# A change to a kernel

A Trainium2 kernel in raw Bass. Each change is traced through the code before it is run; then its result is given, and at the end why.

## The inputs

From the reference program:

~~~python
kernel_name = 'mk_gnn_preln_d2_gnn_r64_a2e471'
~~~

The reference program's inputs, by name, type and shape:

~~~text
x: float32 [100000, 128]
src: int32 [50000]
dst: int32 [50000]
edge_attr_20: float32 [50000, 20]
edge_weight: float32 [50000]
L0_gnn_W_l: float32 [128, 128]
L0_gnn_b_l: float32 [128]
L0_gnn_W_r: float32 [128, 128]
L0_gnn_b_r: float32 [128]
L0_gnn_att: float32 [4, 32]
L0_gnn_bias: float32 [128]
L1_gnn_W_in2f: float32 [128, 128]
L1_gnn_Wf1: float32 [20, 128]
L1_gnn_bf1: float32 [128]
L1_gnn_Wf2: float32 [128, 128]
L1_gnn_bf2: float32 [128]
L1_gnn_Wo1: float32 [128, 128]
L1_gnn_bo1: float32 [128]
L1_gnn_Wo2: float32 [128, 128]
L1_gnn_bo2: float32 [128]
~~~

## The kernel

This version passes the check below. Parts that the changes do not touch are left out, as marked.

~~~python
from contextlib import ExitStack
import concourse.bass as bass
from concourse import mybir
P = 128
F = 128
HEADS = 4
HC = F // HEADS
TILES = 4
C = TILES * P
J = 16
GROUP = J * P
QUADS = J // 4
J_ACT = J - 2
RX = 4
RN = 2
# ... lines 16 to 19 left out
EARLY = (1, 1)
DEPTH = 24
# ... lines 22 to 24 left out
LAG = 12
LEAD = 4
# ... lines 27 to 33 stand in the diff
ACT = mybir.ActivationFunctionType
F32 = mybir.dt.float32
BF16 = mybir.dt.bfloat16
I32 = mybir.dt.int32
def turn(k, u):
    return k + u // 2 + 1
def gnn(nc, x, src, dst, edge_attr, edge_weight, W_l, b_l, W_r, b_r, att, bias,
        W_in, Wf1, bf1, Wf2, bf2, Wo1, bo1, Wo2, bo2, out):
    N = x.shape[0]
    E = src.shape[0]
    RBF = edge_attr.shape[1]
    NC = -(-E // C)
    NC += NC % 2
    NG = -(-N // GROUP)
    FULL = E // C
    REST = E - FULL * C
    assert NG == NC // 2 and NC % PACK == 0
    assert REST and NC == FULL + 1 and NC < P and NC >= 6 and NG >= 4
    x1_dram = nc.dram_tensor("x1_dram", (N, F), F32).ap()
# ... lines 53 to 63 left out
    stage_dram = nc.dram_tensor("stage_dram", (STAGED, 2, P, TILES * F), F32).ap()
    with ExitStack() as ctx:
# ... lines 66 to 73 left out
        bank = [ctx.enter_context(nc.psum_tensor(f"bank{i}", [P, 512], F32)) for i in range(8)]
# ... lines 75 to 107 left out
                     "sum": sb(f"{name}_sum{i}", [P, n]),
# ... lines 109 to 119 left out
        with ExitStack() as place:
# ... lines 121 to 123 left out
            d_x = [at(f"d_x{i}", [P, J * F]) for i in range(RX)]
            d_n = [at(f"d_n{i}", [P, J * F]) for i in range(RN)]
            d_x1 = [at(f"d_x1{i}", [P, J * F]) for i in range(RN)]
# ... lines 127 to 134 left out
        a_gate = sb("a_gate", [P, C])
        a_pv = sb("a_pv", [P, C])
        a_o = two("a_o", [P, C])
        a_xo = [sb(f"a_xo{i}", [P, TILES * F]) for i in range(4)]
# ... lines 139 to 213 left out
        a_xd = [sb(f"a_xd{i}", [P, TILES * F]) for i in range(9)]
# ... lines 215 to 219 left out
        pool_step = sem("pool_step"); sync_step = sem("sync_step")
# ... lines 221 to 224 left out
        xd_loaded = sems("xd_loaded", RX); x1_stored = sems("x1_stored", RN)
# ... lines 226 to 231 left out
        cleared = sem("cleared"); early_scattered = sems("early_scattered"); end_stored = sems("end_stored")
# ... lines 233 to 243 left out
        weighted = sem("weighted"); sum_scan = sem("sum_scan"); out_turned = sem("out_turned")
        x1_ready = sem("x1_ready")
        b_x_ld = sems("b_x_ld"); b_fa_ld = sems("b_fa_ld"); b_goes_ld = sems("b_goes_ld"); b_w_ld = sems("b_w_ld")
        b_src_ld = sems("b_src_ld"); sidx_ld = sems("sidx_ld"); b_col_ld = sems("b_col_ld")
        x1_scattered = sems("x1_scattered"); added = sems("added")
# ... lines 249 to 259 left out
        f_x1_ld = sems("f_x1_ld", RX); f_sum_ld = sems("f_sum_ld", RX); out_stored = sems("out_stored", RN)
# ... lines 261 to 265 left out
        in_slot = [len(range(i, NG, RN)) for i in range(RN)]
        HALF = NC // 2
# ... lines 268 to 276 stand in the diff
            start = g * GROUP if not isinstance(g, int) or g < NG - 1 else N - GROUP
            return a[bass.ds(start, GROUP), :].rearrange("(p j) f -> p (j f)", p=P)
        block = ctx.enter_context(nc.Block())
        @block.sync
        def _(sp):
# ... lines 282 to 289 stand in the diff
            const(cols[:, 5:6], bo1.rearrange("(f o) -> f o", o=1), load_first)
            for n, a in enumerate((b_l, bias, bo2)):
# ... lines 292 to 298 left out
            for n, a in enumerate((b_l, b_r)):
                const(cols[:, 1 + n:2 + n], a.rearrange("(f o) -> f o", o=1))
# ... lines 301 to 316 stand in the diff
            sp.wait_ge(store_setup, 144)
            sp.wait_ge(index_ready, 3)
            sum_flat = sum_dram.rearrange("n f -> (n f)")
            def clear(k):
                if isinstance(k, int) and k == NG - 1:
# ... lines 322 to 325 left out
            def pack_rows(b):
                s = b % 2
                if b >= 2:
                    sp.wait_ge(rows_dve, by_dve(b - 2, "dec"))
                    sp.sem_inc(sync_step, 1)
# ... lines 331 to 334 left out
            def step_a(t):
                if t % PACK == 2 and t < NC:
                    pack_rows(t // PACK)
                c = t - LAG + 1
                if 0 <= c < NC:
                    if c >= 2:
                        sp.wait_ge(weighted, c - 1)
                        sp.sem_inc(sync_step, 1)
                    if c % PACK == 0:
                        sp.wait_ge(rows_dve, by_dve(c // PACK, "beta"))
                        sp.sem_inc(sync_step, 1)
                        sp.dma_start(beta_dram[c // PACK, :, :], p_beta[:, :]).then_inc(beta_stored, 16)
                        sp.wait_ge(beta_stored, 16 * (c // PACK + 1))
                        sp.sem_inc(sync_step, 1)
# ... lines 349 to 352 left out
                c = t - LAG - 1
                if 0 <= c < NC:
                    sp.wait_ge(x1_ready, c + 1)
                    if c >= 2:
                        sp.wait_ge(end_stored[c % 2], 16 * (c // 2))
                    sp.sem_inc(sync_step, 1)
                    sp.dma_start(x1_end_dram[c:c + 1, :, :].rearrange("o p f -> (o p) f"),
                                 a_xo[c % 4][:, :]).then_inc(end_stored[c % 2], 16)
                if t % 2 and t < NC:
                    clear(t // 2)
                if t + DEPTH - LAG - 2 in staged:
                    g = t + DEPTH - LAG - 2
                    i = staged.index(g)
                    if i:
                        sp.wait_ge(stage_loaded, 32 * i)
                        sp.sem_inc(sync_step, 1)
                    for sent in (weighted, x1_ready):
                        sp.wait_ge(sent, g - DEPTH + 1)
                        sp.sem_inc(sync_step, 1)
# ... lines 372 to 378 stand in the diff
            sp.dma_start(whole[:, :], whole_dram.rearrange("n o -> o n").broadcast_to([PR, NC])).then_inc(whole_loaded, 16)
            for t in range(NC + LAG + 2):
# ... lines 381 to 389 stand in the diff
                    sp.wait_ge(b_y_ready, t - 1)
                    sp.sem_inc(sync_step, 1)
                    sp.wait_ge(b_masked, t - 1)
                    sp.sem_inc(sync_step, 1)
                    sp.wait_ge(b_xo_ready, t - 1)
# ... lines 395 to 402 stand in the diff
                    sp.wait_ge(b_fa_turned, t - 1)
# ... lines 404 to 414 stand in the diff
                sp.dma_start(b_goes[s][:, :], goes_dram[bass.ds(NC - 1 - t, 1), :].broadcast_to([P, C])).then_inc(b_goes_ld[s], 16)
                sp.dma_start(b_w[s][:, :], weight_dram[bass.ds(NC - 1 - t, 1), :].broadcast_to([P, C])).then_inc(b_w_ld[s], 16)
                if t0 >= 2:
                    sp.wait_ge(b_at_ready, t - 1)
                    sp.sem_inc(sync_step, 1)
                sp.dma_start(b_src[s][:, :], src_dram[bass.ds(NC - 1 - t, 1), :].broadcast_to([P, C])).then_inc(b_src_ld[s], 16)
                sp.dma_start(b_col[s][:, :], columns[:, bass.ds(8 * (NC - 1 - t), 8)]).then_inc(b_col_ld[s], 16)
# ... lines 422 to 434 stand in the diff
                sp.dma_start(d_x[slot][:, :], node_rows(x1_dram, g)).then_inc(f_x1_ld[slot], 16)
            def step_f(g, slot, more=True):
                if more or g + RX < NG:
                    sp.wait_ge(f_turned, QUADS * g + QUADS)
                    load_sums(g + RX, slot)
                if not isinstance(g, int) or PRE <= g + RX - 1 < NG:
                    load_x1(g + RX - 1, (slot - 1) % RX)
                sp.wait_ge(f_out, QUADS * g + QUADS)
                sp.dma_start(node_rows(out, g), d_x1[slot % RN][:, :]).then_inc(out_stored[slot % RN], 16)
            sp.wait_ge(b_sum_ready, NC)
            for g in range(PRE):
                sp.dma_start(f_pre[g][:, :], node_rows(x1_dram, g)).then_inc(f_x1_ld[g // BATCH], 16)
            for s in range(2):
                sp.wait_ge(added[s], 64 * HALF)
# ... lines 449 to 452 left out
            with sp.Fori(PRE // RX, ROUNDS) as m:
                for i in range(RX):
                    step_f(m * RX + i, i)
            for g in range(ROUNDS * RX, NG):
                if g == NG - 1:
                    sp.wait_ge(out_stored[(g - 1) % RN], 16 * in_slot[(g - 1) % RN])
                step_f(g, g % RX, more=False)
            for i in range(RN):
                sp.wait_ge(out_stored[i], 16 * in_slot[i])
        @block.gpsimd
        def _(pool):
# ... lines 464 to 508 left out
            pool.sem_inc(pool_step, 1)
            pool.dma_start(weight_dram, weight_f[0:NC, :]).then_inc(store_setup, 16)
            pool.wait_ge(keep_ready, 5)
            pool.sem_inc(pool_step, 1)
# ... lines 513 to 522 left out
            def gather_src(t, h):
                if h == 0:
                    if t >= GSEM:
                        pool.wait_ge(gathered[t % GSEM], landed(t - GSEM))
                        pool.sem_inc(pool_step, 1)
                    if t >= DEPTH:
                        pool.wait_ge(weighted, t - DEPTH + 1)
                        pool.sem_inc(pool_step, 1)
                for j in (2 * h, 2 * h + 1):
                    pool.indirect_dma_start(a_xs[t % DEPTH][:, j * F:(j + 1) * F], None, x, column(t, j)).then_inc(gathered[t % GSEM], 16)
            def gather_dst(t, h):
                if h == 0 and t >= DEPTH:
                    pool.wait_ge(x1_ready, t - DEPTH + 1)
                    pool.sem_inc(pool_step, 1)
                for j in (2 * h, 2 * h + 1):
                    pool.indirect_dma_start(a_xd[t % DEPTH][:, j * F:(j + 1) * F], None, x, column(t, TILES + j)).then_inc(gathered[t % GSEM], 16)
            def early_scatters(t):
# ... lines 540 to 548 stand in the diff
                slot = DEPTH - 1 - i % SPARE
                if j == 0 and i >= SPARE:
                    pool.wait_ge(stage_stored, 32 * (i - SPARE + 1))
                    pool.sem_inc(pool_step, 1)
                for rows, n in ((a_xs, 0), (a_xd, TILES)):
# ... lines 554 to 556 left out
            def store_stage(i):
# ... lines 558 to 560 left out
                pool.sem_inc(pool_step, 1)
                for n, rows in enumerate((a_xs, a_xd)):
                    pool.dma_start(stage_dram[i, n, :, :], rows[DEPTH - 1 - i % SPARE][:, :]).then_inc(stage_stored, 16)
# ... lines 564 to 577 stand in the diff
            for t in range(FIRST, DEPTH):
                for h in range(2):
                    gather_src(t, h)
                    gather_dst(t, h)
            rest = [(gather, t, h) for t in range(DEPTH, NC) if t not in staged for gather in (gather_src, gather_dst) for h in range(2)]
            done = 0
            for t in range(NC):
                early_scatters(t)
                until = min(len(rest), -(-len(rest) * (t + 1) // (NC - LAG - 6)))
                for gather, g, h in rest[done:until]:
                    gather(g, h)
                done = max(done, until)
            pool.wait_ge(cleared, 16 * NG)
            def scatters(k, u):
                s = u % 2
                pool.wait_ge(sidx_ld[s], 16 * turn(k, u))
                pool.wait_ge(b_xo_ready, 2 * k + u + 1)
                pool.sem_inc(pool_step, 1)
                for j in range(EARLY[1 - s], TILES):
                    pool.indirect_dma_start(x1_dram, bass.IndirectOffsetOnAxis(ap=sidx[s][:, j:j + 1], axis=0),
                                            b_xo[s][:, j * F:(j + 1) * F], None,
                                            bounds_check=bound, oob_is_err=False).then_inc(x1_scattered[s], 16)
            def adds(k, u, first=False):
                s = u % 2
                pool.wait_ge(b_at_ready, 2 * k + u + 1)
                pool.wait_ge(b_sum_ready, 2 * k + u + 1)
                if not first:
                    pool.wait_ge(added[1 - s], 64 * turn(k, u - 1))
                pool.sem_inc(pool_step, 1)
# ... lines 607 to 617 stand in the diff
            for u in range(2):
                adds(HALF, u - 2)
        def statistics(dve, st, n, six_done, sumdif_done, sq_done, var_done, at, count):
            dve.wait_ge(six_done, count)
            dve.tensor_tensor(st["sum"][:, 0:n], st["six"][:, 0:n, 1], st["six"][:, 0:n, 4], ALU.add)
            dve.tensor_tensor(st["sq"][:, 0:n], st["six"][:, 0:n, 2], st["six"][:, 0:n, 5], ALU.add)
# ... lines 624 to 628 left out
            dve.tensor_tensor(st["var"][:, 0:n], st["sq"][:, 0:n], st["sq2"][:, 0:n], ALU.add).then_inc(var_done, 1)
# ... lines 630 to 634 left out
        def shifts(dve, st, n, rstd_done, shift_done, count):
            dve.wait_ge(rstd_done, count)
            dve.scalar_tensor_tensor(out=st["shift"][:, 0:n], in0=st["sum"][:, 0:n], scalar=-0.5, in1=st["rstd"][:, 0:n],
# ... lines 638 to 640 left out
        def _(dve):
# ... lines 642 to 646 left out
            def output_bias():
                dve.wait_ge(load_first, 16 * N_FIRST)
                dve.wait_ge(pool_setup, 2)
                dve.tensor_scalar(bo1_all[:, :], ident[:, :], 0.0, cols[:, 5:6], ALU.mult, ALU.add)
                dve.tensor_scalar(cols[:, 6:7], cols[:, 5:6], -1.0, None, ALU.mult).then_inc(weights_ready, 1)
                dve.wait_ge(index_turned, 1)
                for j in range(TILES):
                    dve.tensor_tensor(bo_row[:, j * F:(j + 1) * F], bo2_all[:, :], bank[7][:, 0:F], ALU.add)
# ... lines 655 to 668 left out
            def edge_lists():
# ... lines 670 to 675 left out
                dve.scalar_tensor_tensor(out=scatter_f[:, :], in0=goes_f[:, :], scalar=float(SKIP), in1=rawf[:, 1, :],
                                         op0=ALU.mult, op1=ALU.add).then_inc(keep_ready, 1)
# ... lines 678 to 685 left out
            def edge_weights():
# ... lines 687 to 691 left out
                dve.tensor_tensor(wlr[:, :], wl[:, :], wr[:, :], ALU.add)
# ... lines 693 to 702 left out
                dve.tensor_reduce(p_own0[:, 0:HEADS], parts_of.rearrange("p c h -> p h c"), mybir.AxisListType.X, ALU.add)
                link(dve.tensor_reduce(p_own0[:, 8:8 + PACK], parts_of, mybir.AxisListType.X, ALU.add))
# ... lines 705 to 707 left out
                dve.tensor_tensor(cols[:, 3:4], cols[:, 1:2], cols[:, 2:3], ALU.add).then_inc(weights_ready, 1)
            def index_columns():
# ... lines 710 to 721 left out
                for j in range(TILES):
                    last = dve.tensor_scalar(columns[:, :].rearrange("p (c i) -> p i c", i=8)[:, 4 + j, :],
                                             columns[:, :].rearrange("p (c i) -> p i c", i=8)[:, j, :],
                                             -1.0, dump[:, j:j + 1], ALU.mult, ALU.add)
# ... lines 726 to 732 stand in the diff
                    last.then_inc(d_six, 1)
# ... lines 734 to 740 stand in the diff
                if not (isinstance(g, int) and g < 2):
                    dve.wait_ge(d_norm_act, QUADS * (g - 1))
                    dve.wait_ge(d_norm_dve, g - 1)
                statistics(dve, stat_d[slot % 2], J, d_six, d_sumdif, d_sq, d_var, g, g + 1)
            def step_d(g, slot, m, front=True, back=True, back2=True, ahead=True):
# ... lines 746 to 748 left out
                if front:
# ... lines 750 to 753 left out
                if front:
                    dve.wait_ge(d_shift, g + 1)
                    if not (isinstance(g, int) and g < RN):
                        dve.wait_ge(d_turned, QUADS * (g - 1))
                    for j in range(J_ACT, J):
                        last = dve.tensor_scalar(d_n[slot % RN][:, j * F:(j + 1) * F], d_x[slot][:, j * F:(j + 1) * F],
                                                 st["rstd"][:, j:j + 1], st["shift"][:, j:j + 1], ALU.mult, ALU.add)
                    last.then_inc(d_norm_dve, 1)
                if ahead:
                    sums_d(g + 1, *after, 0)
                if back:
                    x1_d(g - 1, *before, 0)
                if ahead:
                    sums_d(g + 1, *after, 1)
                if back:
                    x1_d(g - 1, *before, 1)
                if ahead:
                    statistics_d(g + 1, after[0])
                if back:
                    x1_d(g - 1, *before, 2)
# ... lines 774 to 780 stand in the diff
            with dve.Fori(1, 1 + ROUNDS) as m:
                for i in range(RX):
                    step_d(m * RX + i, i, m)
            for g in range((1 + ROUNDS) * RX, NG + 1):
                step_d(g, g % RX, g // RX, front=g < NG, ahead=g < NG - 1)
            x1_d(NG - 1, (NG - 1) % RX, (NG - 1) // RX, 3)
# ... lines 787 to 789 left out
            def sums_a(t):
# ... lines 791 to 796 left out
                for j in range(TILES):
                    dve.bn_stats(st["six"][:, n + j, :], a_xs[t % DEPTH][:, j * F:(j + 1) * F])
                for j in range(TILES):
                    last = dve.bn_stats(st["six"][:, n + TILES + j, :], a_xd[t % DEPTH][:, j * F:(j + 1) * F])
                if t % 2:
                    last.then_inc(six, 1)
            def tails(b):
# ... lines 804 to 806 left out
                row(dve.tensor_tensor(p_tail[:, 0:C], p_score[:, :], p_last[b % 2][:, 0:C], ALU.add), b, 1)
                row(dve.tensor_reduce(p_col[:, 0:1], p_tail[:, :], mybir.AxisListType.X, ALU.max), b, 2)
                dve.tensor_scalar(p_col[:, 1:2], p_col[:, 0:1], -1.0, None, ALU.mult).then_inc(rows_dve, 1)
            def tail_sums(b):
                dve.wait_ge(rows_act, by_act(b, "tail"))
                dve.tensor_reduce(p_col[:, 2:3], p_tail[:, :], mybir.AxisListType.X, ALU.add).then_inc(rows_dve, 1)
            def tail_logs(b):
                dve.wait_ge(rows_act, by_act(b, "log"))
                row(dve.tensor_tensor(p_col[:, 4:5], p_col[:, 3:4], p_col[:, 0:1], ALU.add), b, 5)
# ... lines 816 to 831 left out
            def carry_den(b):
                dve.wait_ge(rows_act, by_act(b, "ratio"))
                row(dve.tensor_tensor(p_own[:, 0:PACK], p_exp[:, 0:PACK], whole[:, PACK * b:PACK * b + PACK], ALU.mult), b, 10)
                dve.tensor_tensor_scan(p_den[:, 0:PACK], p_own[:, 0:PACK], p_exp[:, 8:8 + PACK], 1.0, ALU.mult, ALU.add).then_inc(rows_dve, 1)
# ... lines 836 to 844 left out
            def run_den(b):
# ... lines 846 to 850 left out
                dve.tensor_tensor_scan(p_run[:, 0:C], p_dec[:, :], p_tail[:, 0:C], 0.0, ALU.mult, ALU.add).then_inc(rows_dve, 1)
# ... lines 852 to 857 left out
            def step_a(t):
                c = t - LAG
                back = 0 <= c < NC
                front = t < NC
# ... lines 862 to 864 left out
                if front:
# ... lines 866 to 869 left out
                    dve.tensor_tensor(a_dif[:, :], a_hd[t % (LAG + 1)][:, :], bank[0][:, :], ALU.subtract).then_inc(differed, 1)
# ... lines 871 to 878 left out
                if front:
# ... lines 880 to 882 left out
                    dve.scalar_tensor_tensor(out=a_u[:, :], in0=bank[2][:, :], scalar=cols[:, 3:4], in1=a_xs[t % DEPTH][:, :],
                                             op0=ALU.add, op1=ALU.max).then_inc(edge_max, 1)
                if back:
# ... lines 886 to 901 stand in the diff
                    carry_max(b)
                if packed and phase == 2:
# ... lines 904 to 907 left out
                if t + LEAD < NC:
                    sums_a(t + LEAD)
# ... lines 910 to 921 stand in the diff
            for t in range(LEAD):
                sums_a(t)
                if t % 2:
# ... lines 925 to 936 stand in the diff
                last = dve.memset(padded[:, :, RBF:RBF + 1], 1.0)
            last.then_inc(ones_set, 1)
            def sums_b(k, u, t0):
                s = u % 2
                dve.wait_ge(b_x_ld[s], 32 * turn(k, u))
                if t0 >= 2:
# ... lines 943 to 949 left out
            def mask_b(k, u):
# ... lines 951 to 956 left out
                dve.scalar_tensor_tensor(out=st["shift"][:, 0:TILES], in0=st["sum"][:, 0:TILES], scalar=-0.5, in1=st["sq"][:, 0:TILES],
                                         op0=ALU.mult, op1=ALU.mult).then_inc(b_shift, 1)
            def step_b(k, u, t0, ahead=True, front=True, mid=True, back=True):
# ... lines 960 to 962 left out
                if mid:
                    dve.wait_ge(b_hf, t)
                    dve.wait_ge(b_goes_ld[o], 16 * turn(k, u - 1))
                    dve.tensor_tensor_scan(b_fill[o][:, ::-1], b_goes[o][:, ::-1], bank[3][:, ::-1],
                                           0.0 if t0 == 1 else b_fill[s][:, 0:1], ALU.mult, ALU.add).then_inc(b_fill_ready, 1)
                    dve.wait_ge(b_filter, t)
                    dve.wait_ge(b_w_ld[o], 16 * turn(k, u - 1))
                    dve.scalar_tensor_tensor(out=b_t[:, :], in0=bank[4][:, :], scalar=cols[:, 4:5], in1=b_w[o][:, :],
                                             op0=ALU.add, op1=ALU.mult).then_inc(b_t_ready, 1)
# ... lines 972 to 978 left out
                if front:
                    dve.wait_ge(b_ln_done, t + 1)
                    dve.scalar_tensor_tensor(out=b_s1[:, :], in0=bank[1][:, :], scalar=0.0, in1=b_ln[:, :],
                                             op0=ALU.max, op1=ALU.add).then_inc(b_s1_ready, 1)
# ... lines 983 to 987 left out
                if back:
# ... lines 989 to 992 left out
                    if t0 >= 4:
                        dve.wait_ge(added[s], 64 * turn(k, u - 4))
                    dve.tensor_tensor(b_at[s][:, :], b_dup[:, :], b_col[s][:, 0:TILES], ALU.add).then_inc(b_at_ready, 1)
                if mid:
                    dve.wait_ge(b_src_ld[o], 16 * turn(k, u - 1))
                    dve.wait_ge(b_col_ld[o], 16 * turn(k, u - 1))
# ... lines 999 to 1023 left out
            def f_ssp(c, q, c0):
# ... lines 1025 to 1027 left out
                dve.scalar_tensor_tensor(out=f_ssp_out[q][:, :], in0=bank[q][:, :], scalar=cols[:, 6:7],
                                         in1=f_ln_out[q % 2][:, :], op0=ALU.max, op1=ALU.add).then_inc(f_s, 1)
            def f_rows(c, q, slot, m, c0):
# ... lines 1031 to 1038 left out
                if q == 0 and c0 >= QUADS * RN:
                    dve.wait_ge(out_stored[slot % RN], 16 * (RX // RN * m + slot // RN))
                dve.tensor_tensor(d_x1[slot % RN][:, q * 512:(q + 1) * 512], bank[4 + q][:, :],
                                  rows[:, q * 512:(q + 1) * 512], ALU.add).then_inc(f_out, 1)
# ... lines 1043 to 1059 left out
        def _(act):
# ... lines 1061 to 1106 left out
            def step_a(t):
                front = t < NC
                ahead = t + 1 < NC
# ... lines 1110 to 1112 left out
                if front:
                    act.wait_ge(turned_dst, t + 1)
                    if t >= LAG + 1:
                        act.wait_ge(based, t - LAG)
                    act.activation(a_hd[t % (LAG + 1)][:, :], bank[1][:, :], ACT.Relu).then_inc(h_dst, 1)
# ... lines 1118 to 1120 left out
                if packed and phase == 1:
                    act.wait_ge(rows_dve, by_dve(b, "sum"))
# ... lines 1123 to 1135 left out
                if ahead:
                    norms_src(t + 1)
                if front:
# ... lines 1139 to 1143 left out
                    act.activation(a_xs[t % DEPTH][:, :], bank[3][:, :], ACT.Copy).then_inc(v_copied, 1)
# ... lines 1145 to 1158 left out
                if ahead:
                    norms_dst(t + 1)
            act.wait_ge(weights_ready, 2)
# ... lines 1162 to 1168 stand in the diff
                step_a(t)
            def softplus(z, ab, ex, ln, z_done, abs_done, exp_done, ln_done, count, bias=0.0, between=lambda: None):
                act.wait_ge(z_done, count)
                act.activation(ab[:, :], z[:, :], ACT.Abs, bias=bias).then_inc(abs_done, 1)
                between()
                act.wait_ge(abs_done, count)
# ... lines 1175 to 1187 stand in the diff
                    act.wait_ge(b_turned, t)
                for j in range(TILES):
# ... lines 1190 to 1196 stand in the diff
                if front:
                    act.wait_ge(b_fa_turned, t + 1)
                    if t0 >= 1:
                        act.wait_ge(b_z1, t)
                    act.activation(b_f[:, :], bank[0][:, 0:P], ACT.Copy).then_inc(b_f_ready, 1)
                    act.wait_ge(b_turned, t + 1)
                    if t0 >= 1:
                        act.wait_ge(b_hf, t)
                    act.activation(b_h[:, :], bank[2][:, :], ACT.Copy).then_inc(b_h_ready, 1)
                    if t0 >= 1:
                        act.wait_ge(b_s1_ready, t)
                    softplus(bank[1], b_abs, b_exp, b_ln, b_z1, b_abs_done, b_exp_done, b_ln_done, t + 1)
                if mid:
                    act.wait_ge(b_msg_turned, t)
                    if t0 >= 3:
                        act.wait_ge(b_summed, t - 2)
                    act.activation(b_rows[o][:, 0, :], bank[5][:, :], ACT.Copy).then_inc(b_part1, 1)
                if ahead:
                    inverse_deviation(act, stat_e[o], TILES, b_var, b_logv, b_rstd, t + 2)
                if mid:
                    act.wait_ge(b_rest1, t)
                    act.activation(b_rows[o][:, 1, :], b_rest[:, :], ACT.Copy).then_inc(b_part2, 1)
                if back:
                    act.wait_ge(b_summed, t - 1)
                    if t0 >= 4:
# ... lines 1222 to 1234 stand in the diff
            step_b(HALF - 1, 1, 5, ahead=False)
            step_b(HALF, 0, 4, ahead=False, front=False)
            step_b(HALF, 1, 5, ahead=False, front=False, mid=False)
# ... lines 1238 to 1240 left out
            def f_network(c, q, c0, ahead=True):
                act.wait_ge(f_abs, c + 1)
                act.activation(f_exp_out[q % 2][:, :], f_abs_out[q % 2][:, :], ACT.Exp, scale=-1.0).then_inc(f_exp, 1)
                if ahead:
# ... lines 1245 to 1252 left out
            with act.Fori(1, NG - 1) as g:
                for q in range(QUADS):
                    f_network(QUADS * g + q, q, QUADS + q)
            for q in range(QUADS):
                f_network(QUADS * (NG - 1) + q, q, QUADS + q, ahead=q < QUADS - 1)
        @block.tensor
        def _(pe):
# ... lines 1260 to 1265 left out
            def output_bias():
# ... lines 1267 to 1274 left out
            def turn_lists():
                pe.wait_ge(keep_ready, 3)
                turn_list(0, bank[4])
                turn_list(1, bank[5])
            def turn_last_list():
                pe.wait_ge(index_ready, 1)
                turn_list(2, bank[4])
            def d_turn(g, slot, q):
# ... lines 1283 to 1286 left out
                if not (isinstance(c, int) and c < QUADS):
                    pe.wait_ge(d_relu, c - 3)
                turn_tiles(bank[q], d_n[slot % RN][:, q * 512:(q + 1) * 512]).then_inc(d_turned, 1)
            def d_multiply(g, q):
                c = QUADS * g + q
                to = bank[6 + q % 2]
                if not (isinstance(c, int) and c < 2):
# ... lines 1294 to 1300 left out
            def step_d(g, slot, front=True, back=True):
                for q in range(QUADS):
                    if back:
                        d_multiply(g - 1, q)
                    if front:
                        d_turn(g, slot, q)
            for g in range(RX):
# ... lines 1308 to 1316 stand in the diff
            for g in range((1 + ROUNDS) * RX, NG + 1):
                step_d(g, g % RX, front=g < NG)
# ... lines 1319 to 1326 left out
            def step_a(t):
                front = t < NC
                ahead = t + 1 < NC
                c = t - LAG
                back = 0 <= c < NC
                if back:
                    hd = a_hd[c % (LAG + 1)]
                    to = bank[6 + c % 2]
                    if c >= 2:
                        pe.wait_ge(x1_ready, c - 1)
# ... lines 1337 to 1340 left out
                if front:
                    hd = a_hd[t % (LAG + 1)]
# ... lines 1343 to 1348 left out
                if ahead:
# ... lines 1350 to 1367 left out
                if back:
                    pe.wait_ge(sum_scan, c + 1)
# ... lines 1370 to 1372 left out
                    last.then_inc(out_turned, 1)
# ... lines 1374 to 1377 left out
            def step_b(k, u, t0, front=True, mid=True, back=True):
                s = u % 2
                t = 2 * k + u
                if front:
                    pe.wait_ge(b_fa_ld[s], 16 * turn(k, u))
# ... lines 1383 to 1488 left out
~~~

## The check

Each version is built for the chip and then run in the instruction-level simulator with its race detector on. The run must end, and the outputs must be finite and agree with the reference within bounds. A version can fail by a data race, a semaphore race, a deadlock, NaN or inf, wrong values, a read of memory that it has not written, or a refusal by the build. The simulator fills memory that was never written with NaN and refuses most reads of bytes that still belong to an earlier tile.

## Change 1, to the kernel above

~~~diff
--- before.py
+++ after.py
@@ -27,7 +27,9 @@
 FAR = 1e30
 BY_DVE = {"max": 3, "sum": 4, "own": 6, "dif": 9, "den": 11, "q": 17, "dec": 18, "scan": 19, "beta": 20}
 BY_ACT = {"score": 1, "tail": 2, "log": 3, "ratio": 4, "lse": 5, "down": 6, "abs": 7, "decayed": 8, "up": 9, "den_log": 10, "rec": 11}
-STAGED = 18
+STAGED = 21
+WHOLE = 18
+RUNS = 1
 FIRST = 18
 SPARE = DEPTH - FIRST
 ALU = mybir.AluOpType
@@ -268,9 +270,16 @@
         bound = N - 1
         ROUNDS = (NG - 1 - RX) // RX
         BATCH = PRE // RX
+        assert WHOLE % 2 == 0 and WHOLE >= 6
         assert J == 4 * TILES and PRE % RX == 0 and PRE + RX < ROUNDS * RX
+        def early_of(c):
+            return TILES if c >= NC - WHOLE else EARLY[c % 2]
+        def early_upto(c):
+            return sum(early_of(i) for i in range(c % 2, c + 1, 2))
         def early(s):
             return EARLY[s] * F
+        def scatters_of(k, u, later):
+            return 2 * k + u >= WHOLE if isinstance(k, int) else later
         def late(s):
             return 16 * (TILES - EARLY[1 - s])
         def node_rows(a, g):
@@ -282,8 +291,7 @@
             def const(tile, a, loaded=load_const):
                 sp.dma_start(tile, a).then_inc(loaded, 16)
             def load(g, slot):
-                for q in range(QUADS):
-                    sp.dma_start(d_x[slot][:, q * 512:(q + 1) * 512], node_rows(x, g)[:, q * 512:(q + 1) * 512]).then_inc(xd_loaded[slot], 16)
+                sp.dma_start(d_x[slot][:, :], node_rows(x, g)).then_inc(xd_loaded[slot], 16)
             load(0, 0)
             const(wl[:, :], W_l, load_first)
             const(wo2[:, :], Wo2, load_first)
@@ -301,16 +309,14 @@
             const(cols[:, 4:5], bf2.rearrange("(f o) -> f o", o=1))
             def store(g, slot):
                 sp.wait_ge(d_x1_ready, QUADS * g + QUADS)
-                for q in range(QUADS):
-                    sp.dma_start(node_rows(x1_dram, g)[:, q * 512:(q + 1) * 512],
-                                 d_x1[slot % RN][:, q * 512:(q + 1) * 512]).then_inc(x1_stored[slot % RN], 16)
+                sp.dma_start(node_rows(x1_dram, g), d_x1[slot % RN][:, :]).then_inc(x1_stored[slot % RN], 16)
             with sp.Fori(0, ROUNDS) as m:
                 for i in range(RX):
                     store(m * RX + i, i)
                     load(m * RX + i + RX, i)
             for g in range(ROUNDS * RX, NG):
                 if g == NG - 1:
-                    sp.wait_ge(x1_stored[(g - 1) % RN], 16 * QUADS * in_slot[(g - 1) % RN])
+                    sp.wait_ge(x1_stored[(g - 1) % RN], 16 * RUNS * in_slot[(g - 1) % RN])
                 store(g, g % RX)
                 if g + RX < NG:
                     load(g + RX, g % RX)
@@ -372,7 +378,7 @@
                     sp.dma_start(a_xs[g % DEPTH][:, :], stage_dram[i, 0, :, :]).then_inc(stage_loaded, 16)
                     sp.dma_start(a_xd[g % DEPTH][:, :], stage_dram[i, 1, :, :]).then_inc(stage_loaded, 16)
             for i in range(RN):
-                sp.wait_ge(x1_stored[i], 16 * QUADS * in_slot[i])
+                sp.wait_ge(x1_stored[i], 16 * RUNS * in_slot[i])
                 sp.sem_inc(sync_step, 1)
             sp.wait_ge(stage_stored, 32 * STAGED)
             sp.sem_inc(sync_step, 1)
@@ -381,9 +387,9 @@
                 step_a(t)
             for s in range(2):
                 sp.wait_ge(end_stored[s], 16 * HALF)
-                sp.wait_ge(early_scattered[s], 16 * EARLY[s] * HALF)
+                sp.wait_ge(early_scattered[s], 16 * early_upto(NC - 2 + s))
             sp.wait_ge(index_ready, 4)
-            def load_rows_b(k, u, t0):
+            def load_rows_b(k, u, t0, later=True):
                 s = u % 2
                 t = 2 * k + u
                 if t0 >= 2:
@@ -395,8 +401,11 @@
                     sp.sem_inc(sync_step, 1)
                 sp.dma_start(b_x[s][:, :], x1_end_dram[bass.ds(NC - 1 - t, 1), :, :].rearrange("o p f -> (o p) f")).then_inc(b_x_ld[s], 16)
                 sp.dma_start(b_end[s][:, :], ends[:, bass.ds(TILES * (NC - 1 - t), TILES)]).then_inc(b_x_ld[s], 16)
-                if t0 >= 2:
-                    sp.wait_ge(x1_scattered[s], late(s) * turn(k, u - 2))
+                if scatters_of(k, u - 2, later):
+                    sp.wait_ge(x1_scattered[s], late(s) * (turn(k, u - 2) - WHOLE // 2))
+                    sp.sem_inc(sync_step, 1)
+                elif t0 >= 2:
+                    sp.wait_ge(sidx_ld[s], 16 * turn(k, u - 2))
                     sp.sem_inc(sync_step, 1)
                 sp.dma_start(sidx[s][:, :], index[:, bass.ds(12 * (NC - 1 - t) + 8, 4)]).then_inc(sidx_ld[s], 16)
                 if t0 >= 2:
@@ -404,11 +413,11 @@
                     sp.sem_inc(sync_step, 1)
                 sp.dma_start(b_fa[s][:, :].rearrange("p (j r) -> p j r", j=TILES)[:, :, 0:RBF],
                              attr_dram[bass.ds((NC - 1 - t) * C, C), :].rearrange("(j p) r -> p j r", p=P)).then_inc(b_fa_ld[s], 16)
-            def step_b(k, u, t0, ahead=True):
+            def step_b(k, u, t0, ahead=True, later=True):
                 s = u % 2
                 t = 2 * k + u
                 if ahead:
-                    load_rows_b(k, u + 1, t0 + 1)
+                    load_rows_b(k, u + 1, t0 + 1, later)
                 if t0 >= 2:
                     sp.wait_ge(b_msg_ready, t - 1)
                     sp.sem_inc(sync_step, 1)
@@ -422,13 +431,18 @@
             load_rows_b(0, 0, 0)
             for u in range(4):
                 step_b(0, u, u)
-            with sp.Fori(2, HALF - 1) as k:
+            with sp.Fori(2, WHOLE // 2) as k:
+                for u in range(2):
+                    step_b(k, u, 4 + u, later=False)
+            for u in range(2):
+                step_b(WHOLE // 2, u, 4 + u)
+            with sp.Fori(WHOLE // 2 + 1, HALF - 1) as k:
                 for u in range(2):
                     step_b(k, u, 4 + u)
             step_b(HALF - 1, 0, 4)
             step_b(HALF - 1, 1, 5, ahead=False)
             for s in range(2):
-                sp.wait_ge(x1_scattered[s], late(s) * HALF)
+                sp.wait_ge(x1_scattered[s], late(s) * (HALF - WHOLE // 2))
             def load_sums(g, slot):
                 sp.dma_start(f_sums[slot][:, :], node_rows(sum_dram, g)).then_inc(f_sum_ld[slot], 16)
             def load_x1(g, slot):
@@ -540,9 +554,9 @@
                 s = t % 2
                 pool.wait_ge(x1_ready, t + 1)
                 if t >= 2:
-                    pool.wait_ge(early_scattered[s], 16 * EARLY[s] * (t // 2))
+                    pool.wait_ge(early_scattered[s], 16 * early_upto(t - 2))
                 pool.sem_inc(pool_step, 1)
-                for j in range(EARLY[s]):
+                for j in range(early_of(t)):
                     pool.indirect_dma_start(x1_dram, column(t, 2 * TILES + j), a_xo[t % 4][:, j * F:(j + 1) * F], None,
                                             bounds_check=bound, oob_is_err=False).then_inc(early_scattered[s], 16)
             def gather_stage(i, j):
@@ -564,14 +578,14 @@
             ahead = [(gather_stage, i, j) for i in range(STAGED) for j in range(TILES)]
             ahead += [(gather, t, h) for t in range(FIRST) for gather in (gather_src, gather_dst) for h in range(2)]
             for n, (gather, t, h) in enumerate(ahead):
-                done = QUADS * (RX + 1) + n * QUADS * (NG - RX - 3) // len(ahead)
+                done = QUADS * (RX - 1) + n * QUADS * (NG - RX - 1) // len(ahead)
                 pool.wait_ge(d_x1_ready, done)
                 pool.sem_inc(pool_step, 1)
                 if n == TILES * STAGED:
                     store_stage(STAGED - 1)
                 gather(t, h)
             for i in range(RN):
-                pool.wait_ge(x1_stored[i], 16 * QUADS * in_slot[i])
+                pool.wait_ge(x1_stored[i], 16 * RUNS * in_slot[i])
                 pool.sem_inc(pool_step, 1)
             pool.wait_ge(stage_stored, 32 * STAGED)
             pool.sem_inc(pool_step, 1)
@@ -607,11 +621,12 @@
                 for j in range(TILES):
                     pool.indirect_dma_start(sum_dram, bass.IndirectOffsetOnAxis(ap=b_at[s][:, j:j + 1], axis=0),
                                             b_sum[s][:, j * F:(j + 1) * F], None, compute_op=ALU.add).then_inc(added[s], 16)
-            for u in range(4):
-                scatters(0, u)
-                if u >= 2:
-                    adds(0, u - 2, first=u == 2)
-            with pool.Fori(2, HALF) as k:
+            for u in range(2, 4):
+                adds(0, u - 2, first=u == 2)
+            with pool.Fori(2, WHOLE // 2) as k:
+                for u in range(2):
+                    adds(k, u - 2)
+            with pool.Fori(WHOLE // 2, HALF) as k:
                 for u in range(2):
                     scatters(k, u)
                     adds(k, u - 2)
@@ -726,7 +741,7 @@
                 last.then_inc(index_ready, 1)
             def sums_d(g, slot, m, half):
                 if half == 0:
-                    dve.wait_ge(xd_loaded[slot], 16 * QUADS * (m + 1))
+                    dve.wait_ge(xd_loaded[slot], 16 * RUNS * (m + 1))
                 for j in range(half * J // 2, (half + 1) * J // 2):
                     last = dve.bn_stats(stat_d[slot % 2]["six"][:, j, :], d_x[slot][:, j * F:(j + 1) * F])
                 if half:
@@ -734,7 +749,7 @@
             def x1_d(g, slot, m, q):
                 dve.wait_ge(d_mm, QUADS * g + q + 1)
                 if q == 0 and not (isinstance(g, int) and g < RN):
-                    dve.wait_ge(x1_stored[slot % RN], 16 * QUADS * (RX // RN * m + slot // RN))
+                    dve.wait_ge(x1_stored[slot % RN], 16 * RUNS * (RX // RN * m + slot // RN))
                 dve.tensor_tensor(d_x1[slot % RN][:, q * 512:(q + 1) * 512], bank[6 + q % 2][:, :],
                                   d_x[slot][:, q * 512:(q + 1) * 512], ALU.add).then_inc(d_x1_ready, 1)
             def statistics_d(g, slot):
@@ -774,7 +789,7 @@
             sums_d(0, 0, 0, 0)
             sums_d(0, 0, 0, 1)
             statistics_d(0, 0)
-            beside = (output_bias, edge_lists, edge_weights, index_columns)
+            beside = (output_bias, edge_lists, index_columns, edge_weights)
             for g in range(RX):
                 step_d(g, g, 0, back=g > 0, back2=g > 1)
                 beside[g]()
@@ -886,16 +901,24 @@
                     s = c % 2
                     dve.wait_ge(spread[s], 64 * (c // 2 + 1))
                     dve.wait_ge(keep_loaded[s], 16 * (c // 2 + 1))
+                    if c >= 1:
+                        dve.wait_ge(sum_scan, c)
                     dve.scalar_tensor_tensor(out=a_gate[:, :], in0=a_beta[s][:, :], scalar=-1.0, in1=a_keep[s][:, :],
                                              op0=ALU.add, op1=ALU.mult)
                     dve.tensor_tensor(a_pv[:, :], a_beta[s][:, :], a_xs[c % DEPTH][:, :], ALU.mult).then_inc(weighted, 1)
                     dve.wait_ge(weighted, c + 1)
-                    if c >= 1:
-                        dve.wait_ge(sum_scan, c)
                     if c >= 2:
                         dve.wait_ge(out_turned, c - 1)
                     dve.tensor_tensor_scan(a_o[s][:, :], a_gate[:, :], a_pv[:, :], a_o[1 - s][:, C - 1:C] if c else 0.0,
                                            ALU.mult, ALU.add).then_inc(sum_scan, 1)
+                c = t - LAG - 1
+                if 0 <= c < NC:
+                    s = c % 2
+                    dve.wait_ge(out_turned, c + 1)
+                    if c >= 4:
+                        dve.wait_ge(end_stored[s], 16 * ((c - 4) // 2 + 1))
+                        dve.wait_ge(early_scattered[s], 16 * early_upto(c - 4))
+                    dve.tensor_tensor(a_xo[c % 4][:, :], bank[6 + s][:, :], a_xd[c % DEPTH][:, :], ALU.add).then_inc(x1_ready, 1)
                 if packed and phase == 0:
                     tail_sums(b)
                 if packed and phase == 1:
@@ -910,12 +933,6 @@
                 if t % 2 == 0 and t + 4 <= NC:
                     pair = (t + 2) // 2
                     shifts(dve, stat_e[pair % 2], 4 * TILES, rstd, shift, pair + 1)
-                if back:
-                    dve.wait_ge(out_turned, c + 1)
-                    if c >= 4:
-                        dve.wait_ge(end_stored[s], 16 * ((c - 4) // 2 + 1))
-                        dve.wait_ge(early_scattered[s], 16 * EARLY[s] * ((c - 4) // 2 + 1))
-                    dve.tensor_tensor(a_xo[c % 4][:, :], bank[6 + c % 2][:, :], a_xd[c % DEPTH][:, :], ALU.add).then_inc(x1_ready, 1)
                 if t % 2 and t + LEAD < NC:
                     pair = (t + LEAD) // 2
                     statistics(dve, stat_e[pair % 2], 4 * TILES, six, sumdif, sq, var, pair, pair + 1)
@@ -925,12 +942,12 @@
                     statistics(dve, stat_e[t // 2], 4 * TILES, six, sumdif, sq, var, t // 2, t // 2 + 1)
             shifts(dve, stat_e[0], 4 * TILES, rstd, shift, 1)
             for i in range(RN):
-                dve.wait_ge(x1_stored[i], 16 * QUADS * in_slot[i])
-            for t in range(NC + LAG):
+                dve.wait_ge(x1_stored[i], 16 * RUNS * in_slot[i])
+            for t in range(NC + LAG + 1):
                 step_a(t)
             for s in range(2):
                 dve.wait_ge(end_stored[s], 16 * HALF)
-                dve.wait_ge(early_scattered[s], 16 * EARLY[s] * HALF)
+                dve.wait_ge(early_scattered[s], 16 * early_upto(NC - 2 + s))
             for i in range(2):
                 padded = b_fa[i][:, :].rearrange("p (j r) -> p j r", j=TILES)
                 dve.memset(padded[:, :, RBF + 1:32], 0.0)
@@ -1162,7 +1179,7 @@
             for pair in range(LEAD // 2):
                 inverse_deviation(act, stat_e[pair], 4 * TILES, var, log_var, rstd, pair + 1)
             for i in range(RN):
-                act.wait_ge(x1_stored[i], 16 * QUADS * in_slot[i])
+                act.wait_ge(x1_stored[i], 16 * RUNS * in_slot[i])
             norms_src(0)
             norms_dst(0)
             for t in range(NC + PACK):
@@ -1175,13 +1192,13 @@
                 act.activation(ex[:, :], ab[:, :], ACT.Exp, scale=-1.0).then_inc(exp_done, 1)
                 act.wait_ge(exp_done, count)
                 act.activation(ln[:, :], ex[:, :], ACT.Ln, scale=0.5, bias=0.5).then_inc(ln_done, 1)
-            def norms_b(k, u, t0):
+            def norms_b(k, u, t0, later=True):
                 s = u % 2
                 t = 2 * k + u
                 st = stat_e[s]
                 act.wait_ge(b_x_ld[s], 32 * turn(k, u))
-                if t0 >= 2:
-                    act.wait_ge(x1_scattered[s], late(s) * turn(k, u - 2))
+                if scatters_of(k, u - 2, later):
+                    act.wait_ge(x1_scattered[s], late(s) * (turn(k, u - 2) - WHOLE // 2))
                 act.activation(b_xo[s][:, early(1 - s):], b_x[s][:, early(1 - s):], ACT.Copy).then_inc(b_xo_ready, 1)
                 act.wait_ge(b_shift, t + 1)
                 if t0 >= 1:
@@ -1190,7 +1207,7 @@
                     last = act.activation(b_n[:, j * F:(j + 1) * F], b_y[s][:, j * F:(j + 1) * F], ACT.Relu,
                                           scale=st["sq"][:, j:j + 1], bias=st["shift"][:, j:j + 1])
                 last.then_inc(b_norm, 1)
-            def step_b(k, u, t0, ahead=True, front=True, mid=True, back=True):
+            def step_b(k, u, t0, ahead=True, front=True, mid=True, back=True, later=True):
                 s = u % 2
                 o = 1 - s
                 t = 2 * k + u
@@ -1222,13 +1239,18 @@
                         act.wait_ge(added[s], 64 * turn(k, u - 4))
                     act.activation(b_sum[s][:, :], bank[6][:, :], ACT.Copy).then_inc(b_sum_ready, 1)
                 if ahead:
-                    norms_b(k, u + 1, t0 + 1)
+                    norms_b(k, u + 1, t0 + 1, later)
             act.wait_ge(ones_set, 1)
             inverse_deviation(act, stat_e[0], TILES, b_var, b_logv, b_rstd, 1)
             norms_b(0, 0, 0)
             for u in range(4):
                 step_b(0, u, u, mid=u >= 1, back=u >= 2)
-            with act.Fori(2, HALF - 1) as k:
+            with act.Fori(2, WHOLE // 2) as k:
+                for u in range(2):
+                    step_b(k, u, 4 + u, later=False)
+            for u in range(2):
+                step_b(WHOLE // 2, u, 4 + u)
+            with act.Fori(WHOLE // 2 + 1, HALF - 1) as k:
                 for u in range(2):
                     step_b(k, u, 4 + u)
             step_b(HALF - 1, 0, 4)
@@ -1308,9 +1330,10 @@
                 step_d(g, g, back=g > 0)
                 if g == 0:
                     output_bias()
+                if g == 1:
+                    turn_lists()
                 if g == 2:
-                    turn_lists()
-            turn_last_list()
+                    turn_last_list()
             with pe.Fori(1, 1 + ROUNDS) as m:
                 for i in range(RX):
                     step_d(m * RX + i, i)
~~~

### Trace

1. The hunks, in diff order.
- STAGED goes 18→21 (`stage_dram`, the stage loops); `WHOLE = 18` and `RUNS = 1` are new.
- `early_of`, `early_upto`, `scatters_of` are new helpers.
- `load` and `store` become one DMA each (`xd_loaded`, `x1_stored`), with every count scaled by RUNS.
- The `early_scattered` totals use `early_upto`.
- `load_rows_b`/`step_b` on sync: new waits for `sidx`, and the loop is split at 9.
- The final `x1_scattered` wait drops by 9 trips.
- Pool: `early_of(t)` scatters, gathers start at `QUADS * (RX - 1)`, and late scatters start at k = 9.
- Vector: `beside` is reordered, the `sum_scan` wait moves up, and the `a_xo` add moves to the following step with one more trip.
- Scalar: `norms_b` and its loops are split at 9.
- Tensor: `turn_lists` after g = 1, `turn_last_list` after g = 2.

2. Merged DMAs. `load` now adds 16 per group, and `sums_d` waits `16 * RUNS * (m + 1)`: group 0 wants 16, group 4 (slot 0, m = 1) wants 32. `store` adds 16 to `x1_stored[slot % RN]`. For g = 2, `x1_d` waits 16*(2*0+1) = 16, one store of slot 0; for g = 4, 16*(2*1+0) = 32, groups 0 and 2. Could two stores share a semaphore in flight? Group g+2 is not computed until group g's store has landed, so no. The last, overlapping group waits for all stores of the other slot, which include g-1. The Trainium skill's DMA page says only the full 16 means landed; each wait uses full multiples.

3. `beside` and the lists. Vector runs `edge_lists` after step 1 and `index_columns` after step 2. Tensor runs `turn_lists` after step 1, waiting `keep_ready` 3, and `turn_last_list` after step 2, waiting `index_ready` 1. Can this cycle? Vector's step 2 needs `d_mm` of group 1, which tensor issues in step 2, after `turn_lists`. So `keep_ready` must reach 3 inside `edge_lists`. Its printed tail, `scatter_f ... .then_inc(keep_ready, 1)`, belongs to that list builder; the earlier increments are left out. `index_columns` after vector step 2 needs tensor's step 2, whose `d_n` vector has already normalised in step 2; no cycle in the printed lines. `weights_ready` still counts output bias, then edge weights.

4. Earlier gathers. At n = 0, done = 4*3 = 12: all four quarters of group 2. `x1_d(g - 1)` in step 3 does quarters 0 to 2; quarter 3 falls after that step's front work at the earliest. Even step 3 follows `beside[2]` on the vector queue, so `index_columns` precedes the signal that releases the first gather. The last n gives less than 12 + 4*(NG-5) = 4*(NG-2), reachable. Slot use stays `DEPTH - 1 - i % SPARE`, with the reuse wait `stage_stored` 32*(i-5), and all end waits use STAGED. The list `staged` itself is left out.

5. The moved add. At step t, vector scans c = t-12, then adds c = t-13. First trip: t = 12 scans 0; t = 13 scans 1, waits `out_turned` 1, reads bank 6, and signals `x1_ready` 1. Does tensor overwrite the bank first? For c = 2 (step 14) it waits `x1_ready` 1, given in vector step 13. Tensor's chunk 1 turn in step 13 goes to bank 7, another bank. Does a cycle appear? Vector step 13 needs `out_turned` 1, sent at tensor's step 12 end after `sum_scan` 1 from vector step 12. Closed. The last trip is t = NC+12: c = NC-1 is added, `back` and `front` are false, and the range was extended by one.

6. Waiters on the later `x1_ready`. Sync step t waits chunk t-13, now made in vector step t. What vector needs ahead of it comes from earlier sync work: the row for c = t-11 is issued before that wait and is used at vector step t+1. Pool: the add of chunk t in step t+13 comes before `sums_a(t+17)`, so only chunks through t+16 need gathering first. The old add sat in step t+12 after `sums_a(t+16)`: the same demand. A staged chunk g loads in sync step g-10 and is first read at vector step g-4. `a_xd[c % DEPTH]` is refilled only after `x1_ready` c+1.

7. `sum_scan` wait. It now precedes the `a_gate` write, so scan c-1 has read `a_gate` before it changes; this tightens. `a_o[s]` still waits `out_turned` c-1.

8. Early scatters. For t ≥ NC-18, four tiles leave `a_xo[t % 4]`. Pool waits `early_upto(t - 2)`, the parity's whole prior total; vector waits `early_upto(c - 4)` before rewriting that slot. With EARLY = 1, c = 4 wants 16, the one scatter of chunk 0. Final: NC-2+s gives each parity's full total. One batch per parity is in flight, so no wait can be filled by a later batch.

9. Late scatters. Phase b's trip t handles chunk NC-1-t, so trips 0 to 17 are exactly the whole-early chunks. Pool begins at k = 9, t = 18, tiles EARLY..3, so no tile is lost or doubled. Adds: 0 and 1 first, then k = 2 gives 2 and 3, k = 8 gives 14 and 15, k = 9 gives 16 and 17. Continuous.

10. Counts at the split. `load_rows_b(k, u+1)` tests 2k+u-1. Loop k = 2..8 peaks at 16, so `later=False` is right. k = 9, u = 0: 17, false; u = 1: 18, true, and the wait is late*(10-9), the first scatter of slot 0. k = 10, u = 0: trip 21, turn(10,-1) = 10, again one trip, t = 19, slot 1. The final wait is HALF-9 trips per slot. Scalar uses the same helper at the same trips.

11. Does losing `x1_scattered` uncover anything for t < 18? `sidx` is unread by pool there, and the reload waits the earlier load (`sidx_ld`). At t = 18 pool waits `sidx_ld` 16*10, the ten loads 0, 2, …, 18. `b_xo` is rewritten by scalar alone with no DMA reader, and `b_x` reuse still waits `b_xo_ready`. Before phase b, sync waits both `early_scattered` totals, so late scatters follow the early ones through `b_x_ld` and `b_xo_ready`.

12. Weighing. No printed line breaks. Residual risk lies in left-out lines: `edge_lists`' count of `keep_ready`, the `staged` positions, and pool's setup. The riskiest new access is the delayed read of bank 6/7 in the `a_xo` add; tensor's `pe.wait_ge(x1_ready, c - 1)` closes it. The forecast is a pass.

Verdict before the run: it passes the check (chance of passing: 77 in 100).

### Result

The version passed the check.

## Why change 1 passed

A near version failed with a data race:

~~~text
RaceCondition: Single-core race (core 0)
WRITE(a_gate) without proper synchronization with prior op READ(a_gate) which is DVE instruction #3417, but this WRITE is only synchronized with DVE instructions through #3416.
[cut]
~~~

From that version to this one:

~~~diff
--- before.py
+++ after.py
@@ -404,4 +404,7 @@
                 if scatters_of(k, u - 2, later):
                     sp.wait_ge(x1_scattered[s], late(s) * (turn(k, u - 2) - WHOLE // 2))
+                    sp.sem_inc(sync_step, 1)
+                elif t0 >= 2:
+                    sp.wait_ge(sidx_ld[s], 16 * turn(k, u - 2))
                     sp.sem_inc(sync_step, 1)
                 sp.dma_start(sidx[s][:, :], index[:, bass.ds(12 * (NC - 1 - t) + 8, 4)]).then_inc(sidx_ld[s], 16)
@@ -899,10 +902,10 @@
                     dve.wait_ge(spread[s], 64 * (c // 2 + 1))
                     dve.wait_ge(keep_loaded[s], 16 * (c // 2 + 1))
+                    if c >= 1:
+                        dve.wait_ge(sum_scan, c)
                     dve.scalar_tensor_tensor(out=a_gate[:, :], in0=a_beta[s][:, :], scalar=-1.0, in1=a_keep[s][:, :],
                                              op0=ALU.add, op1=ALU.mult)
                     dve.tensor_tensor(a_pv[:, :], a_beta[s][:, :], a_xs[c % DEPTH][:, :], ALU.mult).then_inc(weighted, 1)
                     dve.wait_ge(weighted, c + 1)
-                    if c >= 1:
-                        dve.wait_ge(sum_scan, c)
                     if c >= 2:
                         dve.wait_ge(out_turned, c - 1)
~~~

The place most likely to break is the reuse of `a_gate`, a single buffer written and scanned once per chunk by the Vector engine.

Before the change, each step that scanned a chunk c later ran the `a_xo` add of c behind `dve.wait_ge(out_turned, c + 1)`. Tensor raises `out_turned` only after `pe.wait_ge(sum_scan, c + 1)`, so that wait also proved the scan of chunk c complete before the next step rewrote `a_gate`. The change moves the add one step later. The step that scans c now waits `out_turned` only for chunk c-1, so that wait no longer covers scan c.

The moved lines `if c >= 1: dve.wait_ge(sum_scan, c)`, now ahead of the `a_gate` write, restore the order.

The near version kept that wait behind the write. Its message names a write of `a_gate` against an earlier read, #3417, synchronised only through #3416. Likely #3417 is the scan and #3416 the `a_pv` product, which `dve.wait_ge(weighted, c + 1)` covers. The deciding rule comes from the message: program order on Vector does not count as synchronisation, even for a write after a read. The Trainium skill's VectorE page measures a stale read-after-write on one engine; it gives no result for this write-after-read case, so the effect on the chip is open.

The near version also lacked the `sidx_ld` wait before reloading `sidx`; that gap alone was not run.

The trace in hindsight. Step 7 decided it, with the right line and the right order: scan c-1 has read `a_gate` before the next write. Its words "this tightens" are false. The old step's `out_turned` wait for c+1, which rests on `sum_scan` c+1, already gave that order; step 5 followed the moved add without noting that this cover left with it, so the early `sum_scan` wait is a needed replacement. The recounted numbers of the other steps agree with the code, and step 11 gave the `sidx` reload its proper line.

Steps 3, 4 and 12 rested partly on left-out lines: the `keep_ready` increments, the `staged` list and pool's setup. The run shows no fault there in the simulator.

To carry over. When a wait is moved later with the work it guards, check which same-engine buffer reuse it also ordered through another engine, here `a_gate` through `out_turned` and `sum_scan`, and find the line that now orders it.
